# A change to a kernel

A Trainium2 kernel in Tile for eight cores. Each change is traced through the code before it is run; then its result is given, and at the end why.

## The inputs

From the reference program:

~~~python
kernel_name = 'mk_adaln_d1_jaxref_r4_47b42b'
~~~

The reference program's inputs, by name, type and shape, before any split over the cores:

~~~text
L0_attn_input_: bfloat16 [4, 512, 512]
L0_attn_in_proj_w: bfloat16 [3136, 512]
L0_attn_conv1d_weight: bfloat16 [2048, 1, 4]
L0_attn_conv1d_bias: bfloat16 [2048]
L0_attn_z_bias: bfloat16 [1024]
L0_attn_D: bfloat16 [64]
L0_attn_out_proj_w: bfloat16 [512, 1024]
L0_ffn_weight: bfloat16 [512, 512]
L0_ffn_bias: bfloat16 [512]
L0_c: bfloat16 [4, 512]
L0_wmod: bfloat16 [512, 3072]
~~~

## The kernel

This version passes the check below.

~~~python
import numpy as np
import ml_dtypes
import concourse.bass as bass
import concourse.tile as tile
from concourse import mybir
from concourse.libnrt import ArmIdentity
from concourse.kernels.custom_comms.operand import get_peer_info
F32 = mybir.dt.float32
BF = mybir.dt.bfloat16
AF = mybir.ActivationFunctionType
OP = mybir.AluOpType
ET = mybir.EngineType
NARMS = 128
BIG = 1.0e30
def input_shard_spec():
    ab = ("core_a", "core_b")
    return {
        "L0_attn_input_": (ab, None, None),
        "L0_c": (ab, None),
    }
I32 = mybir.dt.int32
def _consts():
    bf = ml_dtypes.bfloat16
    i = np.arange(128)
    same = (i[:, None] // 64) == (i[None, :] // 64)
    tri = ((i[:, None] <= i[None, :]) & same).astype(np.float32)
    striu = ((i[:, None] > i[None, :]) & same).astype(np.float32)
    ind = np.zeros((128, 2, 128), np.float32)
    ind[:64, 0, :] = 1.0
    ind[64:, 1, :] = 1.0
    f32c = np.concatenate([tri, striu, ind.reshape(128, 256)], axis=1)
    roh = np.zeros((16, 8, 64), np.float32)
    for r in range(16):
        roh[r, r % 8, :] = 1.0
    lc = np.zeros((68, 2, 64), np.float32)
    for k in range(64):
        lc[k, :, k + 1:] = 0.0
        for z in range(64):
            if z > k:
                lc[k, :, z] = -BIG
    for cp in range(2):
        for hl in range(2):
            lc[64 + cp * 2 + hl, cp, :] = -1.0
    roh = np.repeat(roh[:, :, None, :], 16, axis=2)
    return f32c.astype(bf), roh.reshape(16, 8192).astype(bf), np.tile(lc.reshape(68, 128), (1, 16)).astype(bf)
def kernel(tc, ins, outs):
    nc = tc.nc
    x_d = ins["L0_attn_input_"]
    w_d = ins["L0_attn_in_proj_w"]
    cw_d = ins["L0_attn_conv1d_weight"]
    cb_d = ins["L0_attn_conv1d_bias"]
    zb_d = ins["L0_attn_z_bias"]
    D_d = ins["L0_attn_D"]
    wo_d = ins["L0_attn_out_proj_w"]
    wf_d = ins["L0_ffn_weight"]
    fb_d = ins["L0_ffn_bias"]
    c_d = ins["L0_c"]
    wm_d = ins["L0_wmod"]
    out_d = outs[0]
    f32c_np, roh_np, lc_np = _consts()
    f32c_d = nc.inline_tensor(f32c_np)
    roh_d = nc.inline_tensor(roh_np)
    lc_d = nc.inline_tensor(lc_np)
    scr = nc.dram_tensor("s_scr", (64, 512), BF)
    scr2 = nc.dram_tensor("s_scr2", (32, 512), BF)
    par_s = nc.sync.partition_id() % 2
    par_g = nc.gpsimd.partition_id() % 2
    par_p = nc.tensor.partition_id() % 2
    quad_s = nc.sync.partition_id() // 2
    quad_v = nc.vector.partition_id() // 2
    ds = bass.ds
    arms = [ArmIdentity(k, n=NARMS) for k in range(NARMS)]
    by_logical = {a.logical: a for a in arms}
    groups = [list(range(8))]
    def peer(arm, r):
        base = arm.logical - arm.logical % 8
        return get_peer_info(arm.pa, by_logical[base + r].pa)
    from contextlib import ExitStack
    with ExitStack() as es:
        sb = es.enter_context(tc.sbuf_pool(name="sb", bufs=1))
        wk = es.enter_context(tc.sbuf_pool(name="wk", bufs=2))
        ek = es.enter_context(tc.sbuf_pool(name="ek", bufs=5))
        el = es.enter_context(tc.sbuf_pool(name="el", bufs=8))
        ps = es.enter_context(tc.psum_pool(name="ps", bufs=8))
        rg = sb.tile([128, 2, 4, 128], BF, name="rg")
        fin = [[sb.tile([128, 8, 256], BF, name=f"fin{r}{hf}") for hf in range(2)] for r in range(2)]
        WX = sb.tile([128, 4, 2, 4, 128], BF, name="WX")
        WoR = sb.tile([128, 4, 512], BF, name="WoR")
        bwA = sb.tile([128, 2, 4, 256], BF, name="bwA")
        cc = es.enter_context(tc.collective(replica_groups=groups, shared_outs=[rg[:], fin[0][0][:], fin[0][1][:], fin[1][0][:], fin[1][1][:], WX[:], WoR[:], bwA[:]], sems=11))
        es.enter_context(tc.manual_schedule(engines={ET.PE, ET.Activation, ET.DVE, ET.SP, ET.Pool}))
        def pf(name):
            return ps.tile([128, 512], F32, name=name, tag="b")
        def pb(name):
            return ps.tile([128, 1024], BF, name=name, tag="b")
        V, A, G = nc.vector, nc.scalar, nc.gpsimd
        x = sb.tile([128, 4, 512], BF, name="x", tag="m_x")
        x_v = x_d[0].rearrange("(t p) d -> p t d", p=128)
        cT = sb.tile([128, 4], BF, name="cT")
        A.dma_start(out=cT[:], in_=c_d[0].rearrange("(k p) -> p k", p=128))
        nc.sync.dma_start(out=x[:, 0:2], in_=x_v[:, 0:2])
        nc.sync.dma_start(out=x[:, 2:4], in_=x_v[:, 2:4])
        wn = sb.tile([128, 4, 512], BF, name="wn", tag="m_wn")
        wq = sb.tile([128, 2, 512], BF, name="wq")
        wdt = sb.tile([32, 512], BF, name="wdt")
        def wload(dst, base, blocks, step):
            nc.sync.dma_start(
                out=dst,
                in_=w_d[ds(base + par_s * step, blocks * 128), :].rearrange("(b p) d -> p b d", p=128),
            )
        wm1 = sb.tile([128, 4, 1024], BF, name="wm1", tag="m_w1")
        wm_v = wm_d.rearrange("(k p) e -> p k e", p=128)
        nc.sync.dma_start(out=wm1[:, 0:2], in_=wm_v[:, 0:2, 0:1024])
        nc.sync.dma_start(out=wm1[:, 2:4], in_=wm_v[:, 2:4, 0:1024])
        wload(wn[:, 0:2, :], 1024, 2, 256)
        nc.sync.dma_start(out=wdt[:], in_=w_d[ds(3072 + par_s * 32, 32), :])
        for z in range(2):
            nc.sync.dma_start(out=wq[:, z, :], in_=w_d[ds(2048 * z + par_s * 512 + quad_s * 128, 128), :])
        wload(wn[:, 2:4, :], 1536, 2, 256)
        cw = sb.tile([128, 8, 4], BF, name="cw")
        cbt = sb.tile([128, 8], BF, name="cbt")
        zbt = sb.tile([128, 4], BF, name="zbt")
        regions = ((0, 4, 0, 512), (4, 2, 1024, 256), (6, 2, 1536, 256))
        for (o, n, base, step) in regions:
            nc.sync.dma_start(out=cbt[:, o:o + n],
                              in_=cb_d[ds(base + par_s * step, n * 128)].rearrange("(b p) -> p b", p=128))
        f32c = sb.tile([128, 512], BF, name="f32c")
        nc.sync.dma_start(out=f32c[:], in_=f32c_d[:, :])
        tri = f32c[:, 0:128]
        striu = f32c[:, 128:256]
        R = sb.tile([84, 8, 16, 64], BF, name="R")
        L = sb.tile([84, 16, 128], BF, name="L")
        nc.sync.dma_start(out=R[68:84].rearrange("p h a s -> p (h a s)"), in_=roh_d[:, :])
        nc.sync.dma_start(out=L[0:68].rearrange("p a z -> p (a z)"), in_=lc_d[:, :])
        ident = sb.tile([128, 128], BF, name="ident")
        G.memset(ident[:], 1.0)
        G.affine_select(out=ident[:], in_=ident[:], pattern=[[-1, 128]], compare_op=OP.is_equal,
                        fill=0.0, base=0, channel_multiplier=1)
        eps = sb.tile([128, 1], F32, name="eps")
        dmy = sb.tile([128, 1], F32, name="dmy")
        G.memset(eps[:], 1e-5)
        for (o, n, base, step) in regions:
            G.dma_start(out=cw[:, o:o + n, :],
                        in_=cw_d[ds(base + par_g * step, n * 128), 0, :].rearrange("(b p) k -> p b k", p=128))
        raw = sb.tile([128, 8, 515], BF, name="raw", tag="m_raw")
        G.memset(raw[:, :, 0:3], 0.0)
        dg = sb.tile([128, 12, 128], BF, name="dg")
        DGI = {5: 0, 7: 1, 3: 2}
        VCONV = (4, 6, 0)
        SCONV = (1, 2)
        def rfill(a):
            G.tensor_copy(out=R[0:64, a:a + 4].rearrange("k h a s -> k (h a) s"),
                          in_=ident[0:64, 0:64].unsqueeze(1).to_broadcast([64, 64, 64]))
        rfill(0)
        cwf = sb.tile([128, 8, 4], F32, name="cwf")
        G.tensor_copy(out=cwf[:], in_=cw[:])
        cbf = sb.tile([128, 8], F32, name="cbf")
        G.tensor_copy(out=cbf[:], in_=cbt[:])
        for o in (5, 7, 3):
            G.affine_select(
                out=dg[:, DGI[o] * 4:DGI[o] * 4 + 4, :],
                in_=cw[:, o:o + 1, :].rearrange("p b k -> p (b k)").unsqueeze(2).to_broadcast([128, 4, 128]),
                pattern=[[0, 4], [-1, 128]], compare_op=OP.is_equal, fill=0.0, base=0,
                channel_multiplier=1,
            )
        zbf = sb.tile([128, 4], F32, name="zbf")
        Db = sb.tile([128, 32], BF, name="Db")
        fbt = sb.tile([128, 4], BF, name="fbt")
        Xp = sb.tile([128, 4, 16, 64], BF, name="Xp")
        wmg = sb.tile([128, 4, 1024], BF, name="wmg", tag="m_g")
        won = sb.tile([128, 4, 512], BF, name="won")
        wo_v = wo_d.rearrange("(b p) e -> p b e", p=128)
        wfn = sb.tile([128, 2, 512], BF, name="wfn")
        xm = sb.tile([128, 2, 512], BF, name="xm")
        def wg(i):
            nc.sync.dma_start(out=wmg[:, :, i * 512:(i + 1) * 512], in_=wm_v[:, :, 1024 + i * 1536:1536 + i * 1536])
        def late1():
            nc.sync.dma_start(out=wfn[:], in_=wf_d[ds(par_s * 256, 256), :].rearrange("(b p) e -> p b e", p=128))
            nc.sync.dma_start(out=won[:], in_=wo_v[:, :, ds(par_s * 512, 512)])
        def late2():
            for r in range(2):
                nc.sync.dma_start(out=xm[:, r, :], in_=x_d[0, ds(r * 256 + par_s * 128, 128), :])
        scT = sb.tile([128, 4], BF, name="scT")
        A.activation(out=scT[:], in_=cT[:], func=AF.Silu)
        def warm(n, w=128):
            junk = pf("junk")
            for _ in range(n):
                nc.tensor.matmul(junk[:, 0:w], lhsT=ident[:], rhs=ident[:, 0:w], start=True, stop=True)
        A.activation(out=dmy[:], in_=eps[:], func=AF.Sqrt)
        st1 = sb.tile([128, 4, 6], F32, name="st1")
        mv1 = sb.tile([128, 4, 2], F32, name="mv1")
        sd1 = sb.tile([128, 4], F32, name="sd1")
        rs1 = sb.tile([128, 4], F32, name="rs1")
        nm1 = sb.tile([128, 1], F32, name="nm1")
        xn = sb.tile([128, 4, 512], BF, name="xn", tag="m_xn")
        dmv = sb.tile([128, 1], F32, name="dmv")
        V.tensor_copy(out=dmv[:], in_=ident[:, ds(quad_v, 1)])
        def xnorm(t):
            V.tensor_scalar(out=xn[:, t, :], in0=x[:, t, :], scalar1=mv1[:, t, 0:1], scalar2=rs1[:, t:t + 1],
                            op0=OP.subtract, op1=OP.mult)
        for tp in range(2):
            for t in (2 * tp, 2 * tp + 1):
                V.bn_stats(out=st1[:, t, :], in_=x[:, t, :])
            if tp == 1:
                V.reciprocal(out=rs1[:, 0:2], in_=sd1[:, 0:2])
            for t in (2 * tp, 2 * tp + 1):
                V.bn_aggr(out=mv1[:, t, :], in_=st1[:, t, :])
            A.activation(out=sd1[:, 2 * tp:2 * tp + 2], in_=mv1[:, 2 * tp:2 * tp + 2, 1], func=AF.Sqrt, bias=eps[:])
        V.scalar_tensor_tensor(out=nm1[:], in0=mv1[:, 1, 0:1], scalar=-1.0, in1=rs1[:, 1:2], op0=OP.mult, op1=OP.mult)
        xnorm(0)
        A.activation(out=xn[:, 1, :], in_=x[:, 1, :], func=AF.Identity, scale=rs1[:, 1:2], bias=nm1[:])
        V.reciprocal(out=rs1[:, 2:4], in_=sd1[:, 2:4])
        xnorm(2)
        xnorm(3)
        def evac(eng, out, in_):
            if eng is A:
                A.copy(out=out, in_=in_)
            else:
                V.tensor_copy(out=out, in_=in_)
        WT = sb.tile([128, 4, 512], BF, name="WT")
        wtd = sb.tile([128, 4, 32], BF, name="wtd")
        def wtrans(bp, eng):
            tps = pb("wtps")
            v = tps[:].rearrange("p (b k q) -> p b k q", b=2, k=4)
            for b2 in range(2):
                for k in range(4):
                    nc.tensor.transpose(v[:, b2, k, :], wn[:, bp * 2 + b2, k * 128:(k + 1) * 128], ident[:])
            if eng is None:
                return v
            evac(eng, WT[:, :, bp * 256:(bp + 1) * 256].rearrange("p k (b q) -> p b k q", b=2), v)
        def share_trans():
            tps = pb("wtps")
            v = tps[:].rearrange("p (z k q) -> p z k q", z=2, k=4)
            for z in range(2):
                for k in range(4):
                    nc.tensor.transpose(v[:, z, k, :], wq[:, z, k * 128:(k + 1) * 128], ident[:])
            return tps
        def share_send(tps):
            V.tensor_copy(out=WX[:, ds(quad_v, 1)].rearrange("p o z k q -> p (o z k q)"), in_=tps[:])
            for arm in tc.SwitchCoreId([ET.Pool], n=NARMS):
                me = arm.logical % 8
                for z in range(2):
                    for d in (2, 4, 6):
                        p = peer(arm, me ^ d)
                        cc.remote_dma(WX[:, me // 2, z], WX[:, me // 2, z], remote_sem=cc.sems[5 + z],
                                      pid=p.peer_pid, routing_id=p.peer_routing_id, dma_engine_mask=p.peer_dma_mask)
            rfill(4)
        def share_recv():
            for z in range(2):
                cc.wait_inc(cc.sems[5 + z], 32, acquire=[WX[:, :, z]])
        def wdt_trans():
            tpd = pb("wtps")
            vd = tpd[:, 0:128].rearrange("p (k q) -> p k q", k=4)
            for k in range(4):
                nc.tensor.transpose(vd[:, k, :], wdt[:, k * 128:(k + 1) * 128], ident[0:32, 0:32])
            A.copy(out=wtd[:], in_=vd)
        mps = pf("mps")
        def mods1(ks):
            for k in ks:
                for j in range(8):
                    nc.tensor.matmul(mps[:, j:j + 1], lhsT=wm1[:, k, j * 128:(j + 1) * 128], rhs=scT[:, k:k + 1],
                                     start=(k == 0 and j == 0), stop=(k == 3), skip_group_check=True)
        jk = pf("junk")
        nc.tensor.matmul(jk[0:64, 0:64], lhsT=ident[:, ds(par_p, 64)], rhs=ident[:, 0:64], start=True, stop=True)
        warm(104, 48)
        mods1((0, 1))
        warm(10)
        def hot(n):
            junk = pf("junk")
            for _ in range(n):
                nc.tensor.matmul(junk[:], lhsT=ident[:], rhs=WT[:, 0, 0:512], start=True, stop=True)
        hv = []
        def htrans(tp):
            tps = pb("hps")
            v = tps[:].rearrange("p (t k q) -> p t k q", t=2, k=4)
            hv.append(v)
            for t2 in range(2):
                for k in range(4):
                    nc.tensor.transpose(v[:, t2, k, :], xn[:, tp * 2 + t2, k * 128:(k + 1) * 128], ident[:])
        htrans(0)
        mods1((2, 3))
        htrans(1)
        mod1 = sb.tile([128, 8], F32, name="mod1")
        V.tensor_copy(out=mod1[:, 0:4], in_=mps[:, 0:4])
        V.tensor_scalar(out=mod1[:, 4:8], in0=mps[:, 4:8], scalar1=1.0, scalar2=None, op0=OP.add)
        hT = sb.tile([128, 4, 512], BF, name="hT", tag="m_h")
        for tp in range(2):
            for k in range(4):
                o = hT[:, k, tp * 256:(tp + 1) * 256].rearrange("p (t q) -> p t q", t=2)
                if tp == 1 and k < 3:
                    A.activation(out=o, in_=hv[tp][:, :, k, :], func=AF.Identity, scale=mod1[:, 4 + k:5 + k],
                                 bias=mod1[:, k:k + 1])
                else:
                    V.tensor_scalar(out=o, in0=hv[tp][:, :, k, :], scalar1=mod1[:, 4 + k:5 + k],
                                    scalar2=mod1[:, k:k + 1], op0=OP.mult, op1=OP.add)
        warm(6)
        wt0 = wtrans(0, None)
        for b2 in range(2):
            V.tensor_copy(out=WT[:, :, b2 * 128:(b2 + 1) * 128], in_=wt0[:, b2])
        wdt_trans()
        shr = share_trans()
        dt = sb.tile([128, 4, 32], F32, name="dt")
        dtf = dt[:].rearrange("p t h -> p (t h)")
        def dtcalc():
            dps = pf("dps")
            dpv = dps[:, 0:128].rearrange("p (t h) -> p t h", t=4)
            for t in range(4):
                for k in range(4):
                    nc.tensor.matmul(dpv[:, t, :], lhsT=hT[:, k, t * 128:(t + 1) * 128], rhs=wtd[:, k, :],
                                     start=(k == 0), stop=(k == 3))
            A.activation(out=dtf, in_=dps[:, 0:128], func=AF.Softplus)
            A.activation(out=dmy[:], in_=eps[:], func=AF.Exp)
        vacc = {}
        cv = sb.tile([128, 8, 512], BF, name="cv")
        zs = sb.tile([128, 4, 512], BF, name="zs")
        bs = cv[:, 4:6, :]
        cs = cv[:, 6:8, :]
        pj = {}
        def proj(e):
            pj[e] = p1 = pf("p1")
            for k in range(4):
                if e >= 8:
                    w = WX[:, e - 8, 1, k, :]
                elif e < 4:
                    w = WX[:, e, 0, k, :]
                else:
                    w = WT[:, k, (e - 4) * 128:(e - 3) * 128]
                nc.tensor.matmul(p1[:], lhsT=w, rhs=hT[:, k, :], start=(k == 0), stop=(k == 3))
        def take(e):
            p1 = pj[e]
            if e >= 8:
                A.activation(out=zs[:, e - 8, :], in_=p1[:], func=AF.Silu, bias=zbf[:, e - 8:e - 7])
            elif e in VCONV:
                acc = ek.tile([128, 512], F32, name="acc")
                A.activation(out=acc[:], in_=p1[:], func=AF.Identity, scale=cwf[:, e, 3:4], bias=cbf[:, e:e + 1])
                vacc[e] = acc
            else:
                A.copy(out=raw[:, e, 3:515], in_=p1[:])
        def vconv(e):
            if e in SCONV:
                acc = vacc[e] = ek.tile([128, 512], F32, name="acc")
                a0 = wk.tile([128, 512], BF, name="a0")
                V.tensor_scalar(out=a0[:], in0=raw[:, e, 3:515], scalar1=cwf[:, e, 3:4], scalar2=cbf[:, e:e + 1],
                                op0=OP.mult, op1=OP.add)
                for k in (2, 1, 0):
                    V.scalar_tensor_tensor(out=acc[:], in0=raw[:, e, k:k + 512], scalar=cwf[:, e, k:k + 1],
                                           in1=a0[:] if k == 2 else acc[:], op0=OP.mult, op1=OP.add)
                return
            acc = vacc[e]
            for d in (1, 2, 3):
                V.scalar_tensor_tensor(out=acc[:, d:512], in0=pj[e][:, 0:512 - d], scalar=cwf[:, e, 3 - d:4 - d],
                                       in1=acc[:, d:512], op0=OP.mult, op1=OP.add)
        def conv(e):
            pj[e] = p2 = pf("p2")
            for k in range(4):
                nc.tensor.matmul(p2[:], lhsT=dg[:, DGI[e] * 4 + k, :], rhs=raw[:, e, k:k + 512], start=(k == 0), stop=(k == 3))
        def silu(e):
            if e in vacc:
                A.activation(out=cv[:, e, :], in_=vacc[e][:], func=AF.Silu)
            else:
                A.activation(out=cv[:, e, :], in_=pj[e][:], func=AF.Silu, bias=cbf[:, e:e + 1])
        dt2 = sb.tile([128, 2, 4, 2, 8, 4], BF, name="dt2")
        ST = sb.tile([64, 512], BF, name="ST")
        ES = sb.tile([32, 512], BF, name="ES")
        sps_keep = []
        dec = sb.tile([128, 2, 4, 2, 8], F32, name="dec")
        decs = sb.tile([128, 4, 32], BF, name="decs")
        rdt = sb.tile([128, 4, 32], F32, name="rdt")
        def dup():
            dv = dt[:].rearrange("p t (g h) -> p t h g", g=4)
            for a in range(2):
                V.tensor_copy(out=dt2[:, 0, :, a], in_=dv)
            for a in range(2):
                V.tensor_tensor(out=dt2[:, 1, :, a], in0=dv, in1=dt2[:, 0, :, a], op=OP.subtract)
        def cums():
            sps = pf("sps")
            sps_keep.append(sps)
            for t in range(4):
                for z in range(2):
                    nc.tensor.matmul(sps[0:64, t * 128:(t + 1) * 128],
                                     lhsT=dt2[:, z, t].rearrange("p a h g -> p (a h g)"), rhs=tri,
                                     start=(z == 0), stop=(z == 1))
            V.tensor_copy(out=ST[:], in_=sps[0:64, :])
            V.tensor_tensor(out=ST[32:64, :], in0=sps[32:64, :], in1=ST[32:64, :], op=OP.subtract)
            nc.sync.dma_start(out=scr[:, :], in_=ST[:])
            wg(0)
        def rows():
            nc.sync.dma_start(out=scr2[:, :], in_=ES[:])
            nc.sync.dma_start(out=L[68:84].rearrange("p a z -> p (a z)"),
                              in_=scr[:, :].rearrange("(a g) t -> a (g t)", g=4))
            for cp in range(2):
                nc.sync.dma_start(
                    out=R[64 + cp * 2:66 + cp * 2].rearrange("o h a s -> o (h a) s"),
                    in_=bass.AP(tensor=scr, offset=cp * 64, ap=[[16384, 2], [128, 128], [1, 64]]))
            wg(1)
            nc.sync.dma_start(out=zbt[:], in_=zb_d[ds(par_s * 512, 512)].rearrange("(b p) -> p b", p=128))
            nc.sync.dma_start(out=Db[:], in_=D_d[ds(par_s * 32, 32)].partition_broadcast(128))
            nc.sync.dma_start(out=fbt[:], in_=fb_d[:].rearrange("(b p) -> p b", p=128))
            late1()
        tps_ = []
        def totals():
            tp_ = pf("tot")
            tps_.append(tp_)
            dtr = [dt2[:, z, :, 0].rearrange("p t h g -> p t g h") for z in range(2)]
            tv = tp_[:, 0:256].rearrange("p (c n) -> p c n", c=2)
            for cp in range(2):
                for z in range(2):
                    nc.tensor.matmul(tv[:, cp, :], lhsT=f32c[:, 256 + cp * 128:384 + cp * 128], rhs=dtr[z],
                                     start=(z == 0), stop=(z == 1))
            for z in range(2):
                nc.tensor.matmul(tp_[:, 256:384], lhsT=striu, rhs=dtr[z], start=(z == 0), stop=(z == 1))
            for g2 in range(2):
                for cp in range(2):
                    src = tv[g2 * 64:(g2 + 1) * 64, cp, :].rearrange("p (t a b h) -> p t a b h", t=4, a=2, b=2)
                    A.activation(out=dec[g2 * 64:(g2 + 1) * 64, cp], in_=src[:, :, :, g2, :], func=AF.Exp, scale=-1.0)
            A.activation(out=decs[:].rearrange("p t h -> p (t h)"), in_=tp_[:, 256:384], func=AF.Exp, scale=-1.0)
        dx = sb.tile([128, 4, 512], BF, name="dx", tag="m_x")
        def dexp():
            G.memset(Xp[:].rearrange("p t h (b q) -> p (t h) b q", q=16)[:, :, 1:3, :], 0.0)
            G.tensor_copy(out=dx[:].rearrange("p t (h q) -> p (t h) q", q=16),
                          in_=decs[:].rearrange("p t h -> p (t h)").unsqueeze(2).to_broadcast([128, 128, 16]))
        def recip():
            G.tensor_tensor(out=rdt[:], in0=rdt[:], in1=Db[:].unsqueeze(1).to_broadcast([128, 4, 32]), op=OP.mult)
        E = sb.tile([128, 4, 512], BF, name="E", tag="m_xn")
        XX = sb.tile([128, 2, 4, 512], BF, name="XX", tag="m_g")
        Xs = XX[:, 0]
        Xd = XX[:, 1]
        Bt = sb.tile([128, 4, 256], BF, name="Bt")
        xps = {}
        def xbp(t):
            xp = xps[t] = pb("xp")
            for j in range(6):
                nc.tensor.transpose(xp[:, j * 128:(j + 1) * 128], cv[:, j, t * 128:(t + 1) * 128], ident[:])
            xq = xp[:, 0:512].rearrange("p (h a q) -> p h a q", a=2, q=16)
            pq = Xp[:, t].rearrange("p h (b q) -> p h b q", q=16)[:, :, 0:4:3, :]
            V.tensor_copy(out=pq, in_=xq)
            V.tensor_copy(out=Bt[:, t, :], in_=xp[:, 512:768])
        def xs(t):
            pq = Xp[:, t].rearrange("p h (b q) -> p h b q", q=16)[:, :, 0:4:3, :]
            V.tensor_tensor(out=Xs[:, t, :].rearrange("p (h a q) -> p h a q", a=2, q=16), in0=pq,
                            in1=dx[:, t, :].rearrange("p (h a q) -> p h a q", a=2, q=16), op=OP.mult)
        dr_ = sb.tile([128, 4, 512], BF, name="dr_")
        def rexp():
            G.tensor_copy(out=dr_[:].rearrange("p t (h q) -> p (t h) q", q=16),
                          in_=rdt[:].rearrange("p t h -> p (t h)").unsqueeze(2).to_broadcast([128, 128, 16]))
        def xd(t, eng=None):
            pq = Xp[:, t].rearrange("p h (b q) -> p h b q", q=16)
            (eng or V).tensor_tensor(out=Xd[:, t, :].rearrange("p (h a q) -> p h a q", a=2, q=16), in0=pq[:, :, 0:4:3, :],
                                     in1=dr_[:, t, :].rearrange("p (h a q) -> p h a q", a=2, q=16), op=OP.mult)
        Gs = sb.tile([128, 4, 4, 64], BF, name="Gs")
        def gmat():
            gp = [pf("gp") for _ in range(2)]
            for t in range(4):
                for cp in range(2):
                    tk = slice(t * 128 + cp * 64, t * 128 + cp * 64 + 64)
                    for a in range(2):
                        for g2 in range(2):
                            o = (t * 2 + a) * 64
                            nc.tensor.matmul(gp[g2][cp * 64:(cp + 1) * 64, o:o + 64],
                                             lhsT=bs[g2 * 64:(g2 + 1) * 64, a, tk], rhs=cs[g2 * 64:(g2 + 1) * 64, a, tk],
                                             start=True, stop=True)
            for g2 in range(2):
                A.copy(out=Gs[:].rearrange("p t (a b) s -> p t a b s", b=2)[:, :, :, g2, :],
                       in_=gp[g2][:].rearrange("p (t a s) -> p t a s", t=4, a=2))
        def expS():
            A.activation(out=ES[:], in_=sps_keep[0][0:32, :], func=AF.Exp, scale=-1.0)
        def expand():
            for h in range(8):
                nc.sync.dma_start(out=E[h * 16:(h + 1) * 16].rearrange("p g t -> p (g t)"),
                                  in_=bass.AP(tensor=scr2, offset=h * 2048, ap=[[0, 16], [1, 2048]]))
        mod2 = sb.tile([128, 8], F32, name="mod2")
        gfb = sb.tile([128, 4], BF, name="gfb")
        am = sb.tile([128, 2], F32, name="am")
        agb = sb.tile([128, 2], F32, name="agb")
        bw = wfn
        WoT = sb.tile([128, 4, 512], BF, name="WoT", tag="m_w1")
        gate = sb.tile([128, 8], F32, name="gate")
        sgn = sb.tile([128, 8], F32, name="sgn")
        dga = sb.tile([128, 4, 128], BF, name="dga")
        dgb = sb.tile([128, 2, 128], BF, name="dgb")
        def modsg():
            mg = pf("mg")
            for k in range(4):
                for j in range(8):
                    nc.tensor.matmul(mg[:, j:j + 1], lhsT=wmg[:, k, j * 128:(j + 1) * 128], rhs=scT[:, k:k + 1],
                                     start=(k == 0 and j == 0), stop=(k == 3), skip_group_check=True)
            V.tensor_copy(out=gate[:], in_=mg[:, 0:8])
            G.tensor_scalar(out=sgn[:], in0=gate[:], scalar1=0.0, scalar2=2.0, op0=OP.is_ge, op1=OP.mult)
            G.tensor_scalar(out=sgn[:], in0=sgn[:], scalar1=1.0, scalar2=None, op0=OP.subtract)
            G.tensor_tensor(out=gate[:], in0=gate[:], in1=sgn[:], op=OP.mult)
            G.tensor_scalar(out=gate[:], in0=gate[:], scalar1=0.25, scalar2=None, op0=OP.max)
            G.tensor_tensor(out=gate[:], in0=gate[:], in1=sgn[:], op=OP.mult)
            G.tensor_tensor(out=gfb[:], in0=gate[:, 4:8], in1=fbt[:], op=OP.mult)
        def gdiag():
            for b in range(4):
                G.tensor_scalar(out=dga[:, b, :], in0=ident[:], scalar1=gate[:, b:b + 1], scalar2=None, op0=OP.mult)
        wm_ = []
        def late3():
            wmb = sb.tile([128, 4, 1024], BF, name="wmb", tag="m_raw")
            nc.sync.dma_start(out=wmb[:], in_=wm_v[:, :, 1536:2560])
            wm_.append(wmb)
        def modsb():
            wmb = wm_[0]
            mb = pf("mb")
            for k in range(4):
                for j in range(8):
                    nc.tensor.matmul(mb[:, j:j + 1], lhsT=wmb[:, k, j * 128:(j + 1) * 128], rhs=scT[:, k:k + 1],
                                     start=(k == 0 and j == 0), stop=(k == 3), skip_group_check=True)
            wm_.append(mb)
        def modsb2():
            mb = wm_[1]
            V.tensor_copy(out=mod2[:, 0:4], in_=mb[:, 0:4])
            V.tensor_scalar(out=mod2[:, 4:8], in0=mb[:, 4:8], scalar1=1.0, scalar2=None, op0=OP.add)
        def absmean(b):
            V.tensor_reduce(out=am[:, b:b + 1], in_=wfn[:, b, :], axis=mybir.AxisListType.X, op=OP.add, apply_absolute_value=True)
        def bdiag():
            G.tensor_tensor(out=agb[:], in0=am[:], in1=gate[:, ds(4 + 2 * par_g, 2)], op=OP.mult)
            G.tensor_scalar(out=agb[:], in0=agb[:], scalar1=1.0 / 256.0, scalar2=None, op0=OP.mult)
        def bdiag2():
            for b in range(2):
                V.tensor_scalar(out=dgb[:, b, :], in0=ident[:], scalar1=agb[:, b:b + 1], scalar2=None, op0=OP.mult)
        def bsign():
            V.tensor_scalar(out=bw[:], in0=wfn[:], scalar1=0.0, scalar2=0.5, op0=OP.is_ge, op1=OP.subtract)
        def wo_trans(j, eng):
            tps = pf("wtf")
            for b in range(4):
                nc.tensor.matmul(tps[:, b * 128:(b + 1) * 128], lhsT=won[:, b, j * 128:(j + 1) * 128],
                                 rhs=dga[:, b, :], start=True, stop=True)
            evac(eng, WoT[:, j, :], tps[:])
        def bw_trans(jp, eng):
            tps = pf("wtf")
            for j in range(2):
                for b in range(2):
                    o = (j * 2 + b) * 128
                    nc.tensor.matmul(tps[:, o:o + 128], lhsT=bw[:, b, (jp * 2 + j) * 128:(jp * 2 + j + 1) * 128],
                                     rhs=dgb[:, b, :], start=True, stop=True)
            evac(eng, bwA[:, 0, jp * 2:jp * 2 + 2, :].rearrange("p j e -> p (j e)"), tps[:])
        def pair_send(dst, src, n):
            for arm in tc.SwitchCoreId([ET.Pool], n=NARMS):
                me = arm.logical % 8
                p = peer(arm, me ^ 1)
                cc.remote_dma(dst, src, remote_sem=cc.sems[n],
                              pid=p.peer_pid, routing_id=p.peer_routing_id, dma_engine_mask=p.peer_dma_mask)
            cc.wait_inc(cc.sems[n], 16, acquire=[dst])
        gts = [sb.tile([128, 2, 4, 128], BF, name=f"gt{r}") for r in range(2)]
        S = [sb.tile([128, 2, 128], BF, name=f"S{c}") for c in range(8)]
        G.memset(S[0][:], 0.0)
        Ms = {}
        NV = 0
        eLs = {}
        def delta(t, gs=(0, 1, 2, 3)):
            for g in gs:
                dl = pf("dl")
                nc.tensor.matmul(dl[:], lhsT=L[:, g * 4 + t, :], rhs=R[:, :, g * 4 + t, :], start=True, stop=True)
                eL = eLs[t, g] = el.tile([128, 8, 64], BF, name="eL")
                A.activation(out=eL[:].rearrange("p h s -> p (h s)"), in_=dl[:], func=AF.Exp)
        def mmul(t, gs=(0, 1, 2, 3), eng=None):
            if t > 3:
                return
            if t not in Ms:
                Ms[t] = wk.tile([128, 4, 8, 64], BF, name="M")
            for g in gs:
                (eng or V).tensor_tensor(out=Ms[t][:, g], in0=eLs[t, g][:],
                                in1=Gs[:, t, g, :].unsqueeze(1).to_broadcast([128, 8, 64]), op=OP.mult)
        sps_ = {}
        def states(c):
            t, cp = c // 2, c % 2
            sp = pf("sp")
            spv = sps_[c] = sp[:, 0:256].rearrange("p (a q) -> p a q", a=2)
            for g in range(4):
                g2, a = g % 2, g // 2
                nc.tensor.matmul(spv[g2 * 64:(g2 + 1) * 64, a, :],
                                 lhsT=Bt[cp * 64:(cp + 1) * 64, t, g * 64:(g + 1) * 64],
                                 rhs=Xs[cp * 64:(cp + 1) * 64, t, g * 128:(g + 1) * 128],
                                 start=True, stop=True)
            if c == 0:
                A.copy(out=S[1][:], in_=spv)
            elif c < 5:
                evac_s(c)
        def evac_s(c, eng=A):
            se = sb.tile([128, 2, 128], F32, name=f"se{c}")
            evac(eng, se[:], sps_[c])
            sps_[c] = se[:]
        def chain(c):
            if c == 0:
                return
            t, cp = c // 2, c % 2
            tm = wk.tile([128, 2, 128], F32, name="tm")
            eng = V if c < NV else G
            eng.tensor_tensor(
                out=tm[:].rearrange("p a (h q) -> p (a h) q", q=16),
                in0=S[c][:].rearrange("p a (h q) -> p (a h) q", q=16),
                in1=dec[:, cp, t].rearrange("p a h -> p (a h)").unsqueeze(2).to_broadcast([128, 16, 16]),
                op=OP.mult)
            eng.tensor_tensor(out=S[c + 1][:], in0=tm[:], in1=sps_[c], op=OP.add)
        yys = {}
        def yoff(t):
            yo = [pf("yo") for _ in range(2)]
            for cp in range(2):
                c = 2 * t + cp
                tk = slice(c * 64, c * 64 + 64)
                for g in range(4):
                    g2, a = g % 2, g // 2
                    o = (cp * 2 + a) * 64
                    nc.tensor.matmul(yo[g2][:, o:o + 64], lhsT=S[c][g2 * 64:(g2 + 1) * 64, a, :],
                                     rhs=cs[g2 * 64:(g2 + 1) * 64, a, tk], start=True, stop=True)
            yys[t] = [yo]
        def ydiag(t, acc=False, later=False):
            yd = [pf("yd") for _ in range(2)]
            for cp in range(2):
                for g in range(4):
                    nc.tensor.matmul(yd[cp][:, g * 64:(g + 1) * 64], lhsT=Xd[:, t, g * 128:(g + 1) * 128],
                                     rhs=ident[:, cp * 64:(cp + 1) * 64], start=(g == 0), stop=False, skip_group_check=True)
            yys[t].append(yd)
            if acc:
                gacc(t)
            if not later:
                yheads(t, (0, 1, 2, 3))
        def yheads(t, gs):
            M = Ms[t]
            yd = yys[t][1]
            for g in gs:
                for a in range(2):
                    for j in range(4):
                        h = g * 8 + j * 2 + a
                        for cp in range(2):
                            nc.tensor.matmul(
                                yd[cp][32 * j:32 * j + 32, g * 64:(g + 1) * 64],
                                lhsT=Xp[cp * 64:(cp + 1) * 64, t, h // 2, a * 32:a * 32 + 32],
                                rhs=M[cp * 64:(cp + 1) * 64, g, j * 2 + a, :],
                                start=False, stop=False, skip_group_check=True)
        t12 = {}
        def gate1(t):
            yo = yys[t][0]
            t1 = wk.tile([128, 4, 2, 64], BF, name="t1")
            t12[t] = t1
            for g2 in range(2):
                V.tensor_tensor(
                    out=t1[:].rearrange("p (a b) c s -> p a b c s", b=2)[:, :, g2],
                    in0=yo[g2][:, 0:256].rearrange("p (c a s) -> p a c s", c=2, a=2),
                    in1=E[:, g2::2, t * 128:(t + 1) * 128].rearrange("p a (c s) -> p a c s", c=2),
                    op=OP.mult)
        def gacc(t, fill=0):
            yd = yys[t][1]
            for cp in range(2):
                nc.tensor.matmul(yd[cp][:, 0:256], lhsT=ident[:], rhs=t12[t][:, :, cp, :], start=False, stop=True,
                                 skip_group_check=True)
            if fill:
                junk = pf("junk")
                for _ in range(fill):
                    nc.tensor.matmul(junk[:, 0:256], lhsT=ident[:], rhs=WT[:, 0, 0:256], start=True, stop=True)
        def gate3(t):
            yd = yys[t][1]
            for cp in range(2):
                V.tensor_tensor(out=gts[t // 2][:, t % 2, :, cp * 64:(cp + 1) * 64],
                                in0=yd[cp][:, 0:256].rearrange("p (g s) -> p g s", g=4),
                                in1=zs[:, :, t * 128 + cp * 64:t * 128 + cp * 64 + 64], op=OP.mult)
        def exchange(r):
            for arm in tc.SwitchCoreId([ET.Pool], n=NARMS):
                me = arm.logical % 8
                p = peer(arm, me ^ 1)
                cc.remote_dma(rg[:, r], gts[r][:, 1 - me % 2], remote_sem=cc.sems[r],
                              pid=p.peer_pid, routing_id=p.peer_routing_id, dma_engine_mask=p.peer_dma_mask)
            cc.wait_inc(cc.sems[r], 16, acquire=[rg[:, r]])
        ops = {}
        HF = (slice(0, 256), slice(256, 512))
        def outproj(r, part, hfs=(0, 1)):
            if part == 0:
                if hfs[0] == 0:
                    ops[r] = [pf("op") for _ in range(2)]
                for hf in hfs:
                    nc.tensor.matmul(ops[r][hf][:, 0:256], lhsT=ident[:], rhs=xm[:, r, HF[hf]], start=True, stop=False,
                                     skip_group_check=True)
                    for j in range(4):
                        nc.tensor.matmul(ops[r][hf][:, 0:256], lhsT=gts[r][:, ds(par_p, 1), j, :].rearrange("p a q -> p (a q)"),
                                         rhs=WoT[:, j, HF[hf]], start=False, stop=False, skip_group_check=True)
            else:
                for hf in range(2):
                    for j in range(4):
                        nc.tensor.matmul(ops[r][hf][:, 0:256], lhsT=rg[:, r, j, :], rhs=WoR[:, j, HF[hf]], start=False,
                                         stop=True, skip_group_check=True)
        tl = {}
        def presqrt():
            A.activation(out=dmy[:], in_=eps[:], func=AF.Sqrt)
        def stats(r, mid=None):
            st = sb.tile([128, 2, 6], F32, name=f"st2{r}")
            mv = sb.tile([128, 2], F32, name=f"mv2{r}")
            ve = sb.tile([128, 1], F32, name=f"ve{r}")
            rs = sb.tile([128, 1], F32, name=f"rs{r}")
            nm = sb.tile([128, 1], F32, name=f"nm{r}")
            dr = sb.tile([128, 128], BF, name=f"dr{r}")
            xc = wk.tile([128, 512], BF, name="xc")
            for hf in range(2):
                V.bn_stats(out=st[:, hf, :], in_=ops[r][hf][:, 0:256])
            V.bn_aggr(out=mv[:], in_=st[:])
            if mid:
                mid()
            A.activation(out=ve[:], in_=mv[:, 1:2], func=AF.Sqrt, bias=eps[:])
            V.tensor_scalar(out=nm[:], in0=mv[:, 0:1], scalar1=-1.0, scalar2=None, op0=OP.mult)
            V.tensor_scalar(out=xc[:, 0:256], in0=ops[r][0][:, 0:256], scalar1=mv[:, 0:1], scalar2=None, op0=OP.subtract)
            A.activation(out=xc[:, 256:512], in_=ops[r][1][:, 0:256], func=AF.Identity, bias=nm[:])
            V.reciprocal(out=rs[:], in_=ve[:])
            V.tensor_scalar(out=dr[:], in0=ident[:], scalar1=rs[:], scalar2=None, op0=OP.mult)
            tl[r] = (xc, dr)
        def normT(r):
            xc, dr = tl[r]
            h2 = wk.tile([128, 4, 128], BF, name="h2")
            for k in (0, 2, 1, 3):
                hp = ops[r][k // 2][:, 256 + (k % 2) * 128:384 + (k % 2) * 128]
                nc.tensor.matmul(hp, lhsT=xc[:, k * 128:(k + 1) * 128], rhs=dr[:], start=False, stop=True,
                                 skip_group_check=True)
            for k in (0, 2, 1, 3):
                hp = ops[r][k // 2][:, 256 + (k % 2) * 128:384 + (k % 2) * 128]
                if k < 2:
                    V.tensor_scalar(out=h2[:, k, :], in0=hp, scalar1=mod2[:, 4 + k:5 + k], scalar2=mod2[:, k:k + 1],
                                    op0=OP.mult, op1=OP.add)
                else:
                    A.activation(out=h2[:, k, :], in_=hp, func=AF.Identity, scale=mod2[:, 4 + k:5 + k],
                                 bias=mod2[:, k:k + 1])
            tl[r] = h2
        def ffn_const(r):
            for b in range(4):
                nc.tensor.matmul(ops[r][b // 2][:, (b % 2) * 128:(b % 2 + 1) * 128],
                                 lhsT=gfb[:, b:b + 1].to_broadcast([128, 128]), rhs=ident[:], start=False, stop=False,
                                 skip_group_check=True)
        def ffn(r, hfs=(0, 1)):
            h2 = tl[r]
            for hf in hfs:
                c0 = hf * 256
                op = ops[r][hf]
                for k in (0, 2, 1, 3):
                    nc.tensor.matmul(op[:, 0:256], lhsT=h2[:, k, :], rhs=bwA[:, ds(par_p if hf == 0 else 1 - par_p, 1), k, :].rearrange("p o e -> p (o e)"), start=False,
                                     stop=True, skip_group_check=True)
        def ffn_out(r, engs, hfs=(0, 1)):
            for hf in hfs:
                evac(engs[hf], fin[r][hf][:, 0], ops[r][hf][:, 0:256])
        out_v = out_d.rearrange("b (r q p) e -> r q p b e", r=2, q=2, p=128)
        def gather(r, parts):
            for arm in tc.SwitchCoreId([ET.Pool, ET.SP], n=NARMS):
                me = arm.logical % 8
                for hf, n in enumerate(parts):
                    if me == 0:
                        cc.wait_inc(cc.sems[n], 80, acquire=[fin[r][hf][:, 1:8]])
                        for q in (1, 0):
                            nc.sync.dma_start(out=out_v[r, q, :, :, HF[hf]], in_=fin[r][hf][:, q::2])
                    else:
                        p = peer(arm, 0)
                        cc.remote_dma(fin[r][hf][:, me], fin[r][hf][:, 0], remote_sem=cc.sems[n],
                                      pid=p.peer_pid, routing_id=p.peer_routing_id, dma_engine_mask=p.peer_dma_mask)
        dtcalc()
        share_send(shr)
        dup()
        V.reciprocal(out=rdt[:], in_=dt[:])
        proj(4)
        take(4)
        wt3 = wtrans(1, None)
        evac(A, WT[:, :, 256:512].rearrange("p k (b q) -> p b k q", b=2), wt3)
        cums()
        totals()
        expS()
        rows()
        proj(5)
        vconv(4)
        take(5)
        late2()
        proj(6)
        take(6)
        vconv(6)
        proj(7)
        take(7)
        share_recv()
        proj(0)
        take(0)
        vconv(0)
        proj(1)
        take(1)
        dexp()
        recip()
        proj(2)
        take(2)
        vconv(1)
        proj(3)
        take(3)
        delta(0)
        rexp()
        G.tensor_copy(out=zbf[:], in_=zbt[:])
        conv(5)
        modsg()
        gdiag()
        conv(3)
        conv(7)
        vconv(2)
        absmean(0)
        absmean(1)
        silu(4)
        silu(0)
        silu(5)
        silu(1)
        silu(3)
        silu(2)
        expand()
        late3()
        bdiag()
        bsign()
        proj(8)
        silu(6)
        silu(7)
        proj(9)
        xbp(0)
        xs(0)
        xbp(1)
        xs(1)
        xd(0, G)
        take(8)
        take(9)
        proj(10)
        states(0)
        states(1)
        gmat()
        chain(1)
        wo_trans(0, V)
        bdiag2()
        states(2)
        states(3)
        chain(2)
        chain(3)
        xd(1, G)
        xbp(2)
        xs(2)
        xbp(3)
        xs(3)
        proj(11)
        take(10)
        take(11)
        A.activation(out=dmy[:], in_=eps[:], func=AF.Exp)
        states(4)
        yoff(0)
        delta(1, (0, 1))
        mmul(0, (0, 1, 2))
        gate1(0)
        mmul(0, (3,))
        ydiag(0, False, True)
        yheads(0, (0, 1, 2))
        states(5)
        states(6)
        evac_s(5)
        evac_s(6)
        gacc(0)
        yheads(0, (3,))
        modsb()
        chain(4)
        gate3(0)
        delta(1, (2,))
        chain(5)
        xd(2, G)
        yoff(1)
        delta(1, (3,))
        mmul(1, (0, 1, 2))
        modsb2()
        delta(2, (0, 1))
        gate1(1)
        mmul(1, (3,))
        ydiag(1, False, True)
        yheads(1, (0, 1, 2))
        delta(2, (2,))
        gacc(1)
        yheads(1, (3,))
        delta(2, (3,))
        mmul(2, (0,))
        gate3(1)
        wo_trans(1, A)
        yoff(2)
        chain(6)
        wo_trans(2, A)
        wo_trans(3, A)
        exchange(0)
        pair_send(WoR[:, 0:2], WoT[:, 0:2], 7)
        xd(3, G)
        pair_send(WoR[:, 2:4], WoT[:, 2:4], 8)
        gate1(2)
        delta(3, (0, 1))
        mmul(2, (1, 2, 3))
        ydiag(2, True)
        delta(3, (2, 3))
        yoff(3)
        bw_trans(0, A)
        bw_trans(1, A)
        gate3(2)
        mmul(3, (0, 1))
        gate1(3)
        mmul(3, (2,))
        mmul(3, (3,), G)
        pair_send(bwA[:, 1], bwA[:, 0], 9)
        ydiag(3, False, True)
        outproj(0, 0, (0,))
        gacc(3)
        yheads(3, (0, 1, 2, 3))
        outproj(0, 0, (1,))
        presqrt()
        gate3(3)
        exchange(1)
        outproj(0, 1)
        stats(0)
        outproj(1, 0)
        ffn_const(0)
        normT(0)
        outproj(1, 1)
        ffn(0)
        stats(1, lambda: ffn_out(0, (A, A), (0,)))
        ffn_out(0, (A, A), (1,))
        gather(0, (2, 10))
        ffn_const(1)
        normT(1)
        hot(1)
        warm(6)
        ffn(1)
        ffn_out(1, (V, A))
        gather(1, (3, 4))
~~~

## The check

Each version is built for the chip and then run in the instruction-level simulator with its race detector on. The run must end, and the outputs must be finite and agree with the reference within bounds. A version can fail by a data race, a semaphore race, a deadlock, NaN or inf, wrong values, a read of memory that it has not written, or a refusal by the build. The simulator fills memory that was never written with NaN and refuses most reads of bytes that still belong to an earlier tile. Tile gives a tile its slot at its first write; tiles of one tag take their slots in the order in which the code first writes them, while other ready work may be reordered; a deadlock over slots is found when the kernel is built.

## Change 1, to the kernel above

~~~diff
--- before.py
+++ after.py
@@ -563,10 +563,15 @@
                 (eng or V).tensor_tensor(out=Ms[t][:, g], in0=eLs[t, g][:],
                                 in1=Gs[:, t, g, :].unsqueeze(1).to_broadcast([128, 8, 64]), op=OP.mult)
         sps_ = {}
+        sp5_ = []
         def states(c):
             t, cp = c // 2, c % 2
-            sp = pf("sp")
-            spv = sps_[c] = sp[:, 0:256].rearrange("p (a q) -> p a q", a=2)
+            if c == 6:
+                sp, o = sp5_[0], 256
+            else:
+                sp, o = pf("sp"), 0
+                sp5_[:] = [sp]
+            spv = sps_[c] = sp[:, o:o + 256].rearrange("p (a q) -> p a q", a=2)
             for g in range(4):
                 g2, a = g % 2, g // 2
                 nc.tensor.matmul(spv[g2 * 64:(g2 + 1) * 64, a, :],
@@ -843,8 +848,9 @@
         yheads(0, (0, 1, 2))
         states(5)
         states(6)
-        evac_s(5)
-        evac_s(6)
+        se56 = sb.tile([128, 2, 2, 128], F32, name="se56")
+        evac(A, se56[:].rearrange("p c a q -> p (c a q)"), sp5_[0][:])
+        sps_[5], sps_[6] = se56[:, 0], se56[:, 1]
         gacc(0)
         yheads(0, (3,))
         modsb()
~~~

### Trace

1. The diff, hunk by hunk.
   - Hunk 1 adds the list `sp5_`. For c == 6, `states` takes no new tile of tag "b" and uses columns 256:512 of the tile in `sp5_[0]`. Every other c takes `pf("sp")` at offset 0 and records it.
   - Hunk 2 replaces `evac_s(5)` and `evac_s(6)` with one ScalarE copy of the whole 512-column tile into a new SBUF tile `se56`, and points `sps_[5]` and `sps_[6]` at its halves.
   - No semaphore and no DRAM tensor changes.

2. Does c == 6 find the tile of c == 5? The calls run `states(0)` to `states(4)`, then `states(5)`, `states(6)`. Each call up to 5 executes `sp5_[:] = [sp]`, so after `states(5)` the list holds the bank of chunk 5. `states(7)` is never called. The name resolves correctly.

3. Shapes. `sp` is [128, 512] F32, which is 2048 bytes, one bank. `sp[:, 256:512].rearrange("p (a q) -> p a q", a=2)` is [128, 2, 128]. Each matmul writes `spv[g2 * 64:(g2 + 1) * 64, a, :]`, 64 partitions by 128 columns. For chunk 6, a = 0 writes columns 256:384 and a = 1 writes 384:512. Nothing leaves the bank.

4. Is every byte of the bank written before the wide copy? Chunk 5: g = 0, 1, 2, 3 give (g2, a) = (0,0), (1,0), (0,1), (1,1), so columns 0:256 on both partition halves. Chunk 6 gives the same four on columns 256:512. The copy `evac(A, se56[:].rearrange(...), sp5_[0][:])` reads 128 x 512 elements, all covered, and depends on all eight matmuls through the same tile. No unwritten read.

5. Do the `start=True` flags of chunk 6 damage chunk 5? The Trainium skill's PSUM page states that `first_mm` clears the written bits of the whole bank over the touched quadrants but leaves the data. Every matmul here is a complete group with `start=True, stop=True`, and nothing later accumulates into columns 0:256. The values survive, so the flags alone do no harm.

6. Consumers. `chain(5)` adds `sps_[5]`, now `se56[:, 0]`, of shape [128, 2, 128], to `tm[:]` of the same shape, on GpSimd because NV = 0. `chain(6)` uses `se56[:, 1]`. Both are SBUF, which GpSimd may read, and the copy comes before both in the code. Space: `se5` and `se6` took 1024 bytes each per partition; `se56` takes 2048. No growth.

7. Slots of tag "b". One fewer tile is taken, between the tiles `yd` of `ydiag(0)` and `mb`. The shared tile is released by the ScalarE copy, which waits only on the eight matmuls. Those need `Bt` and `Xs` for t = 2 and t = 3, written by `xbp(2)`, `xs(2)`, `xbp(3)`, `xs(3)` earlier in VectorE order. No cycle appears.

8. Which rows of the array do the two chunks use? The operands are `lhsT=Bt[cp * 64:(cp + 1) * 64, t, ...]` and `rhs=Xs[cp * 64:(cp + 1) * 64, t, ...]`. Chunk 5 has t = 2, cp = 1, so K = 64 from partition 64: row tile 64. Chunk 6 has t = 3, cp = 0, so K = 64 from partition 0: row tile 0. Before the change each call had its own bank, so each bank saw a single cp and a single row tile. After it, one bank receives row tile 64 and then row tile 0.

9. Can these be in flight together? The end of chunk 5 and start of chunk 6 on the PE queue are:
   - chunk 5, g = 2: row 64, column 0, quadrants 0 and 1, columns 128:256.
   - chunk 5, g = 3: row 64, column 64, quadrants 2 and 3, columns 128:256.
   - chunk 6, g = 0: row 0, column 0, quadrants 0 and 1, columns 256:384.
   - chunk 6, g = 1: row 0, column 64, quadrants 2 and 3, columns 256:384.
   These are 64x64 tiles at four distinct array positions. The Trainium skill's TensorE page describes matmuls on distinct tiles as running concurrently, starting about 4 ns apart. Its in-order completion does not separate their writes cycle by cycle. The PSUM page says two TensorE writes from different row tiles of one tiling mode into one bank and quadrant raise the collision, and that different columns of the bank do not help.

10. Does something stand between the two calls to drain PE? `states(5)` and `states(6)` are adjacent, and PE is under `manual_schedule`, so no other PE work is placed there. Chunk 6's inputs come from `xbp(3)` and `xs(3)` on VectorE, ahead of `mmul(0, ...)`. The preceding `yheads(0, (0, 1, 2))` already needed those `mmul` outputs, so PE has passed that point and chunk 6 has no fresh wait. Even such a wait would be on VectorE, not on chunk 5. Tile orders two TensorE instructions on one bank by queue order only, which is exactly what does not suffice across row tiles.

11. How do the unchanged row-tiled users stand? `gmat` reads rows at `g2 * 64` and writes `gp[g2]`; `yoff` reads `S[c][g2 * 64...]` and writes `yo[g2]`; `yheads` reads rows at `cp * 64` and writes `yd[cp]`. Each keeps one 64-row tile per bank. The shared bank of chunks 5 and 6 is the only place where two half-height row tiles meet.

12. Weighing. Indices, coverage, flags, consumers, slots and space all close. What remains is chunk 5 from row tile 64 and chunk 6 from row tile 0, writing the same bank and quadrants back to back with no semaphore between them. The data bytes are disjoint, so a detector looking only at bytes would be satisfied; one that tracks banks and row tiles would not. The forecast is a PSUM bank conflict between TensorE writes.

Verdict before the run: it fails with a data race (chance of passing: 20 in 100).

### Result

The version failed with a data race.

~~~text
concourse.bass_interp.WorkerRaceCondition: Worker process crashed during simulation: 1 (exit code 1), 2 (exit code 1), 3 (exit code 1), 4 (exit code 1), 5 (exit code 1), 6 (exit code 1), 7 (exit code 1), 8 (exit code 1)
Worker 1 raised bass_rust.PsumBankConflict: PSUM bank conflict (core 0): PE WRITE(sp_1728) and the earlier PE WRITE(sp_1728) both use PSUM bank 2, partitions 0-31, and nothing orders them: the earlier instruction is PE instruction #944 and engine PE is only synchronized with PE instructions through #798. PSUM collision: two Tensor Engine matmuls from different row tiles (stationary operands at SBUF partitions 64 and 0, tiling mode 64x64) write the same PSUM bank quadrant (partitions 0-63 and 0-63) without ordering. The PE array runs different row tiles of one tiling mode concurrently; on trn2  [cut]
Prior Instruction I-1731 :  PE Matmult out=[dt.float32@sp_1728_set+128:[[512, 64], [1, 128]]] in=[dt.bfloat16@XX_446_set+263424:[[4096, 64], [1, 128]], dt.bfloat16@Bt_447_set+66176:[[1024, 64], [1, 64]]] start_tensor_calc=True stop_tensor_calc=True tile_size=(64, 64) tile_position=(64, 0) ldweights=False  layer=timed_kernel
Current Instruction I-1733 :  PE Matmult out=[dt.float32@sp_1728_set+256:[[512, 64], [1, 128]]] in=[dt.bfloat16@XX_446_set+1536:[[4096, 64], [1, 128]], dt.bfloat16@Bt_447_set+768:[[1024, 64], [1, 64]]] start_tensor_calc=True stop_tensor_calc=True tile_size=(64, 64) tile_position=(0, 0) ldweights=False  layer=timed_kernel
Prior Instruction Traceback:
File "kernel.py", line 849, in kernel
states(5)
File "kernel.py", line 577, in states
nc.tensor.matmul(spv[g2 * 64:(g2 + 1) * 64, a, :],
~~~

## Trying a fix

Steps 8 to 10 found this: `sp_1728_set+128` is chunk 5, g = 2, from partition 64 (I-1731); `+256` is chunk 6, g = 0, from partition 0 (I-1733). PE knows only #798, not #944. With nothing ordering their matmuls, two chunks of `states` that share a bank need equal `cp`: chunks 4 and 6 keep the wide copy.

~~~diff
--- before.py
+++ after.py
@@ -564,12 +564,13 @@
                                 in1=Gs[:, t, g, :].unsqueeze(1).to_broadcast([128, 8, 64]), op=OP.mult)
         sps_ = {}
-        sp5_ = []
+        sp4_ = []
         def states(c):
             t, cp = c // 2, c % 2
             if c == 6:
-                sp, o = sp5_[0], 256
+                sp, o = sp4_[0], 256
             else:
                 sp, o = pf("sp"), 0
-                sp5_[:] = [sp]
+                if c == 4:
+                    sp4_[:] = [sp]
             spv = sps_[c] = sp[:, o:o + 256].rearrange("p (a q) -> p a q", a=2)
             for g in range(4):
@@ -581,5 +582,5 @@
             if c == 0:
                 A.copy(out=S[1][:], in_=spv)
-            elif c < 5:
+            elif c < 4:
                 evac_s(c)
         def evac_s(c, eng=A):
@@ -849,7 +850,8 @@
         states(5)
         states(6)
-        se56 = sb.tile([128, 2, 2, 128], F32, name="se56")
-        evac(A, se56[:].rearrange("p c a q -> p (c a q)"), sp5_[0][:])
-        sps_[5], sps_[6] = se56[:, 0], se56[:, 1]
+        se46 = sb.tile([128, 2, 2, 128], F32, name="se46")
+        evac(A, se46[:].rearrange("p c a q -> p (c a q)"), sp4_[0][:])
+        sps_[4], sps_[6] = se46[:, 0], se46[:, 1]
+        evac_s(5)
         gacc(0)
         yheads(0, (3,))
~~~

Chunks 4 and 6 both have `cp` 0, so their bank sees only row tile 0; chunk 5 has its own bank. The new risk is slots: the tile of chunk 4 stays live over two `yo`, two `dl`, two `yd` and the `sp` of chunk 5, which makes exactly eight. Its copy precedes `mb` and `chain(4)`. SBUF space stays at 3072 bytes for the three chunks, so a pass is likely. Chance of passing: 90 in 100.

The patched version passed the check.

The run confirms that chunks 4 and 6 can share a bank in this order and that the bank count holds; the patched version was not run on a chip. The patch cures the fault: no two row tiles write the shared bank of chunks 4 and 6, and one wide copy still serves two chunks. It gives up the early copy of chunk 4, whose bank stays held until the wide copy after `states(6)`.

## Why change 1 failed

The rule is per bank and quadrant: matmuls from different row tiles of one tiling mode need an ordering even where their columns are disjoint, and issue order on PE does not supply it. It stands in the message and on the Trainium skill's PSUM page. Before the change, `pf("sp")` on every call of `states` kept each bank to one `cp`. The hazard is one of the chip too: the page reports such writes measured, with error 1004 at four or more fp32 columns, and these matmuls write 128. This kernel was not run on a chip.

The trace in hindsight. The forecast was right. Step 8 decided it, by reading row tile 64 for chunk 5 and row tile 0 for chunk 6; steps 9 and 10 hold as well.

The result settles step 12's doubt whether the detector tracks row tiles or only bytes: it tracks row tiles. The first error does not by itself test steps 4 to 6 (coverage, flags, consumers). The patched version passed, and no second fault showed.

To carry over. When two matmul groups that use only part of the array's rows (K = 64 here) are merged into one PSUM bank, compare the start partitions of their SBUF operands: different row tiles of one tiling mode writing one bank and quadrant need an ordering even if their columns are disjoint.
